# A change to a kernel

A Trainium2 kernel in raw Bass. Each change is traced through the code before it is run; then its result is given, and at the end why.

## The inputs

From the reference program:

~~~python
kernel_name = 'mk_flamingo_gated_d1_seqx_r2_0bf9e9'
~~~

The reference program's inputs, by name, type and shape:

~~~text
x: float32 [16, 256, 1024]
ctx_512: float32 [16, 256, 256]
g_xattn: float32 [1]
g_ffn: float32 [1]
L0_ffn_w_cls: float32 [64, 1024]
L0_ffn_bias: float32 [64]
L0_ffn_w_gate_up: float32 [32, 1024, 1024]
L0_ffn_w_down: float32 [32, 512, 1024]
~~~

## The kernel

This version passes the check below. Parts that the changes do not touch are left out, as marked.

~~~python
from contextlib import ExitStack
import concourse.bass as bass
from concourse import mybir
F32 = mybir.dt.float32
F16 = mybir.dt.float16
I32 = mybir.dt.int32
U32 = mybir.dt.uint32
ALU = mybir.AluOpType
ACT = mybir.ActivationFunctionType
AXX = mybir.AxisListType.X
P = 128
D = 32
G = 4
KV = 8
NH = G * KV
S = 256
T2 = S // P
H = NH * D
KB = H // P
NROUTED = 32
NALL = 64
TOPK = 8
CAP = 512
CT = CAP // P
FF = 512
FB = FF // P
# ... lines 27 to 29 left out
XS_SCALE = 64.0
C_SCALE = 16.0
W_SCALE = 256.0
A_SCALE = 32.0
M_SCALE = 32768.0
P_LOG = 12
# ... lines 36 to 42 stand in the diff
    def add(self, instruction):
        instruction.then_inc(self.sem, 1)
        self.n += 1
        return self.base + self.n
    def wait(self, value=None):
# ... lines 48 to 50 left out
def gated_block_kernel(nc, x, ctx_512, g_xattn, g_ffn, w_cls, bias, w_gate_up, w_down, out, nb=16, ne=NROUTED):
    ntok = nb * S
# ... lines 53 to 56 left out
    gu_v = w_gate_up.rearrange("e (k p) (h f) -> e p k h f", p=P, h=2)
    dn_v = w_down.rearrange("e (k p) h -> e p k h", p=P)
    pairs = nc.dram_tensor("pairs", [ntok, 2 * H], F16).ap()
    lists = nc.dram_tensor("lists", [NROUTED * CAP, 2], I32).ap()
    pairs_v = pairs.rearrange("(b t p) h -> b p t h", p=P, t=T2)
    lists_v = lists.rearrange("(e c p) w -> e p c w", p=P, c=CT)
    lists_all = lists.rearrange("(p a) w -> p (a w)", p=P)
    with ExitStack() as whole:
        stack = [whole]
        def sb(name, shape, dt=F32):
            return stack[-1].enter_context(nc.sbuf_tensor(name, shape, dt))
        def sem(name):
            return whole.enter_context(nc.semaphore(name))
        psum = whole.enter_context(nc.psum_tensor("psum", [P, 8, 512], F32))
        ident = sb("ident", [P, P], F16)
        spare = sb("spare", [P, 4])
        filled = sb("filled", [1, NROUTED], I32)
# ... lines 74 to 92 stand in the diff
        xs = sb("xs", [P, T2, 2, H], F16)
        xt = sb("xt", [P, 2, T2, KB, P], F16)
        wc = sb("wc", [P, KB, 2, NALL], F16)
        stats = sb("stats", [P, 2, T2, 2, 6])
# ... lines 97 to 102 left out
        recip = sb("recip", [P, T2, G])
# ... lines 104 to 108 left out
        tri = sb("tri", [P, P], F16)
        ones = sb("ones", [P, P], F16)
# ... lines 111 to 122 left out
        topi = sb("topi", [P, T2, TOPK], U32)
        topf = sb("topf", [P, T2, TOPK])
        left = sb("left", [P, T2, NALL])
        mask = sb("mask", [P, T2, NALL], F16)
# ... lines 127 to 138 left out
        dest = sb("dest", [P, T2 * TOPK], I32)
        entry = sb("entry", [P, T2 * TOPK, 2], I32)
        wcraw = at[0:NALL, 0].rearrange("p h d -> p (h d)")
        wcpair = phi[0:NALL, 0:2, :]
# ... lines 143 to 150 stand in the diff
        sg = sb("sg", [P, 2, CAP])
        a32 = sb("a32", [P, 2, CAP])
        apair = sb("apair", [P, 2, FB, CAP], F16)
        ys = sb("ys", [P, CT, H])
        ps_s = psum[:, 0:2, :]
        ps_t = psum[:, 2:6, :].rearrange("p (r b) n -> p r (b n)", r=2)
        ps_v = psum[:, 6, 0:T2 * G * 33].rearrange("p (t g d) -> p t g d", t=T2, g=G)
        ps_x = psum[:, 7, :]
        ps_x16 = psum[:, 7, :].bitcast(F16)
        ps_gu = psum[:, 0:4, :].rearrange("p (r h) n -> p r h n", r=2)
        ps_y = psum[:, 4:6, :]
        ps_g16 = [psum[:, 6, :].bitcast(F16), psum[:, 7, :].bitcast(F16)]
        small_in = sem("small_in")
        x1_in, cx_in, xr_in = sem("x1_in"), sem("cx_in"), sem("xr_in")
# ... lines 165 to 171 stand in the diff
        consts = sem("consts")
        dve_order = sem("dve_order")
        pool_order = sem("pool_order")
        setup_dve = sem("setup_dve")
        setup_act = sem("setup_act")
# ... lines 177 to 190 left out
        t_full, t_free = sem("t_full"), sem("t_free")
# ... lines 192 to 201 left out
        wpair_hi, wpair_lo = sem("wpair_hi"), sem("wpair_lo")
        gt_full, gt_free = sem("gt_full"), sem("gt_free")
        gu_full = sem("gu_full")
        sg_ready, a32_ready = sem("sg_ready"), sem("a32_ready")
        ahi_ready, alo_ready = sem("ahi_ready"), sem("alo_ready")
        y_full, y_free = sem("y_full"), sem("y_free")
        def on(b, lag):
            return not isinstance(b, int) or 0 <= b + lag < nb
        def at_step(b, n):
            return isinstance(b, int) and b == n
        def fills_of(step):
            lag = {"K": 1, "Q": 1, "M": 1, "X": -2, "L": -2, "C": -2}
            return [f for f in FILLS if on(step, {"M1": 0, "X0": -1}.get(f, lag[f[0]]))]
        def nth_fill(step, name):
            if isinstance(step, int):
                return sum(len(fills_of(i)) for i in range(-2, step)) + fills_of(step).index(name) + 1
            return nth_fill(2, name) + len(FILLS) * (step - 2)
# ... lines 219 to 224 left out
        def nth_norm1(b):
            return 2 * b - 2 + (max(0, 3 - b) if isinstance(b, int) else 0)
        def nth_norm2(b):
            return 2 * b + 5 - (max(0, b + 4 - nb) if isinstance(b, int) else 0)
        def loops(eng, step):
            for b in range(-2, 3):
                step(b, b % 2)
            with eng.Fori(0, (nb - 6) // 2) as i:
                step(2 * i + 3, 1)
                step(2 * i + 4, 0)
            for b in range(nb - 3, nb + 3):
                step(b, b % 2)
        def is_first(b):
            return isinstance(b, int) and b == 0
        def loops2(eng, step):
            step(0, 0, False)
            with eng.Fori(0, (ne - 2) // 2) as i:
                step(2 * i + 1, 1, False)
                step(2 * i + 2, 0, False)
            step(ne - 1, 1, True)
        block = whole.enter_context(nc.Block())
        @block.sync
        def _(sp):
            sp.dma_start(gates[:, 0:1], g_xattn.rearrange("(a b) -> a b", a=1).to_broadcast([P, 1])).then_inc(small_in, 16)
            sp.dma_start(gates[:, 1:2], g_ffn.rearrange("(a b) -> a b", a=1).to_broadcast([P, 1])).then_inc(small_in, 16)
            sp.dma_start(bias_b[:], bias.rearrange("(a b) -> a b", a=1).to_broadcast([P, NALL])).then_inc(small_in, 16)
            sp.dma_start(wcraw, w_cls).then_inc(small_in, 16)
            sp.wait_ge(consts, 1)
            sp.dma_start(lists_all, empty[:].rearrange("p a w -> p (a w)")).then_inc(lists_set, 16)
            def load_a(b):
                if not is_first(b):
                    sp.wait_ge(qlo_ready, 2 * b)
                    sp.wait_ge(kd_ready, b)
                sp.dma_start(x1[:], x_v[b]).then_inc(x1_in, 16)
                sp.dma_start(cx[:], c_v[b].rearrange("p t (k d) -> p t k d", d=D)).then_inc(cx_in, 16)
            def maxima_rows(b, par, hf):
                sp.wait_ge(x_free, fill_m(b, hf))
                hs = hf * NH // 2
                for part in range(2):
                    sp.dma_start(qs[96 + part:97 + part, par, hs:hs + NH // 2, :],
                                 mrow[16 * part:16 * part + 16, hf, :]).then_inc(mrow_in[hf], 16)
            def load_r(b):
                if not is_first(b):
                    sp.wait_ge(x2_ready, b)
                sp.dma_start(xr[:], x_v[b]).then_inc(xr_in, 16)
            def store_x2(b):
                sp.wait_ge(x2_ready, b + 1)
                sp.dma_start(o_v[b], x2[:]).then_inc(x2_out, 16)
            def store_pairs(b):
                sp.wait_ge(xs_ready, b + 1)
                sp.dma_start(pairs_v[b], xs[:].rearrange("p t a h -> p t (a h)")).then_inc(pairs_out, 16)
            def step(b, par):
                if on(b, 2):
                    load_a(b + 2)
                if on(b, 0):
                    maxima_rows(b, par, 1)
                if on(b, -1):
                    store_x2(b - 1)
                if on(b, 0):
                    load_r(b)
                if on(b, 1):
                    maxima_rows(b + 1, 1 - par, 0)
                if on(b, -1):
# ... lines 288 to 308 stand in the diff
                sp.dma_start(slots[:, par], lists_v[e]).then_inc(slots_in[par], 16)
            loops(sp, step)
            sp.wait_ge(lists_out, 16 * T2 * TOPK * nb)
            sp.wait_ge(stage1, 4)
            sp.wait_ge(x2_out, 16 * nb)
            sp.wait_ge(pairs_out, 16 * nb)
            get_slots(0, 0)
# ... lines 316 to 325 stand in the diff
        @block.gpsimd
        def _(pool):
            def const(ins):
                ins.then_inc(pool_order, 1)
# ... lines 330 to 332 left out
            const(pool.iota(empty[:], pattern=[[0, NROUTED * CT], [0, 2]], base=int(NO_SLOT), channel_multiplier=0))
            pool.memset(ident[:], 0.0).then_inc(consts, 1)
            pool.wait_ge(consts, 1)
            const(pool.affine_select(out=ident[:], in_=ident[:], compare_op=ALU.not_equal, fill=1.0, base=0,
# ... lines 337 to 351 left out
            const(pool.memset(ks[96:98, :, :, :], M_SCALE))
# ... lines 353 to 355 left out
            def carry_wait(n):
                pool.wait_ge(pool_order, n0 + n)
                pool.tensor_tensor(spare[:, 2:3], spare[:, 3:4], spare[:, 3:4], ALU.mult).then_inc(pool_order, 1)
# ... lines 359 to 370 left out
            def low_probs(b, kv):
                for tt in range(2):
                    if tt == 0 and kv % 2 == 0:
                        continue
                    u = 2 * kv + tt
                    pool.wait_ge(phi_dve if tt == 0 else phi_act, 8 * b + kv + 1)
                    if not (is_first(b) and kv < 4):
                        pool.wait_ge(v_full, 8 * b + kv - 3)
                    pool.tensor_tensor(plo[:, u % 8], prob[:, u % 4], phi[:, u % 8], ALU.subtract).then_inc(plo_pool, 1)
            def scatter(b, n0, n1):
                if n0 == 0:
                    if is_first(b):
                        pool.wait_ge(lists_set, 16)
                    pool.wait_ge(entry_ready, b + 1)
                    carry_wait(b)
                for n in range(n0, min(n1, T2 * TOPK)):
                    pool.indirect_dma_start(
                        out=lists, out_offset=bass.IndirectOffsetOnAxis(ap=dest[:, n:n + 1].bitcast(U32), axis=0),
                        in_=entry[:, n, :], in_offset=None, bounds_check=NROUTED * CAP - 1,
                        oob_is_err=False).then_inc(lists_out, 16)
            def step(b, par):
                for kv in range(KV):
                    if on(b, 0):
                        low_probs(b, kv)
                    if kv == 0 and on(b, 2):
                        norm1(b + 2)
                    if kv == 3 and on(b, -1):
                        norm2(b - 1)
                    if kv in (2, 4) and on(b, 2):
                        low_q(b + 2, par, kv // 4)
                    if on(b, -3):
                        scatter(b - 3, 3 * kv, 3 * kv + 3)
            loops(pool, step)
            pool.wait_ge(lists_out, 16 * T2 * TOPK * nb)
            pool.memset(slots[:], 0).then_inc(stage1, 1)
            pool.wait_ge(stage1, 4)
            pool.wait_ge(pairs_out, 16 * nb)
            pool.wait_ge(x2_out, 16 * nb)
            pool.memset(xg[:], 0.0).then_inc(pool_order, 1)
            n0 += nb + 1
            pool.wait_ge(pool_order, n0)
            def gather(e, par):
                pool.wait_ge(slots_in[par], 8 * e + 16 if par == 0 else 8 * (e + 1))
                if not is_first(e):
                    pool.wait_ge(gt_full, 8 * e)
                carry_wait(0 if is_first(e) else (CT + 1) * (e - 1) + 1)
                for c in range(CT):
                    pool.indirect_dma_start(
                        out=xg[:, c].rearrange("p a h -> p (a h)"), out_offset=None, in_=pairs,
                        in_offset=bass.IndirectOffsetOnAxis(ap=slots[:, par, c, 0:1].bitcast(U32), axis=0),
                        bounds_check=ntok - 1, oob_is_err=False).then_inc(gathered, 16)
            def add(e, par, last):
                if not is_first(e):
                    pool.wait_ge(added, 16 * CT * e)
                for c in range(CT):
                    pool.wait_ge(y_free, 8 * e + 5 + c)
                    carry_wait((CT + 1) * e + c + (2 if not last else 1))
                    pool.indirect_dma_start(
                        out=o_rows, out_offset=bass.IndirectOffsetOnAxis(ap=slots[:, par, c, 0:1].bitcast(U32), axis=0),
                        in_=ys[:, c, :], in_offset=None, bounds_check=ntok - 1, oob_is_err=False,
                        compute_op=ALU.add).then_inc(added, 16)
            def step2(e, par, last):
                if not last:
                    gather(e + 1, 1 - par)
                add(e, par, last)
            gather(0, 0)
            loops2(pool, step2)
            pool.wait_ge(added, 16 * CT * ne)
        @block.scalar
        def _(act):
            act.wait_ge(small_in, 64)
            act.activation(tgate[:], gates[:], ACT.Tanh).then_inc(setup_act, 1)
            act.activation(wcpair[:, 0, :], wcraw, ACT.Copy, scale=W_SCALE).then_inc(setup_act, 1)
            act.wait_ge(consts, 2)
            def hi_q(b, par, t):
                if t == 0:
                    act.wait_ge(nmr_ready, nth_norm1(b))
                    if not (isinstance(b, int) and b < 2):
                        act.wait_ge(x_full, of_p(b - 2, "Q7"))
                for c in range(2):
                    act.activation(qd[:, par, t, :, c, :], x1[:, t].rearrange("p (h d) -> p h d", d=D), ACT.Identity,
                                   scale=rstd[:, 0, t:t + 1], bias=nmr[:, 0, t:t + 1]).then_inc(qhi_ready, 1)
            def hi_k(b):
                act.wait_ge(cx_in, 16 * (b + 1))
                if not is_first(b):
                    act.wait_ge(x_full, of_p(b - 1, "K1"))
                    act.wait_ge(vd_ready, b)
                for c in (0, 2):
                    act.activation(kd[:, :, :, c * D:(c + 1) * D], cx[:], ACT.Copy, scale=C_SCALE).then_inc(khi_ready, 1)
            def hi_x(b):
                act.wait_ge(nmr_ready, nth_norm2(b))
                if not is_first(b):
                    act.wait_ge(x_full, of_r(b - 1, "X3"))
                    act.wait_ge(pairs_out, 16 * b)
                for t in range(T2):
                    act.activation(xs[:, t, 0, :], x2[:, t], ACT.Identity, scale=rstd[:, 1, t:t + 1],
                                   bias=nmr[:, 1, t:t + 1]).then_inc(xhi_ready, 1)
            def k_stack(b, par, u):
                act.wait_ge(x_full, of_p(b, f"K{u}"))
                act.activation(ks[0:96, par, 4 * u:4 * u + 4, :].rearrange("p k s -> p (k s)"), ps_x16[0:96, :],
                               ACT.Copy).then_inc(x_free, 1)
            def q_stack(b, par, kv):
                act.wait_ge(x_full, of_p(b, f"Q{kv}"))
                act.activation(qs[0:96, par, G * kv:G * kv + G, :].rearrange("p k s -> p (k s)"), ps_x16[0:96, :],
                               ACT.Copy).then_inc(x_free, 1)
            def m_rows(b, hf):
                act.wait_ge(x_full, fill_m(b, hf))
                if not is_first(b):
                    act.wait_ge(mrow_in[hf], 32 * b)
                act.activation(mrow[:, hf, :], ps_x16[0:32, 0:S], ACT.Copy).then_inc(x_free, 1)
            def x_stack(b, u):
                act.wait_ge(x_full, of_r(b, f"X{u}"))
                act.activation(xt[:, u % 2, u // 2].rearrange("p k s -> p (k s)"), ps_x16[:, :],
                               ACT.Copy).then_inc(x_free, 1)
            def router_exp(b):
                act.wait_ge(lneg_ready, b + 1)
                for t in range(T2):
                    act.activation(lexp[:, t], lg[:, t], ACT.Exp, bias=lneg[:, t:t + 1],
                                   scale=1.0 / (XS_SCALE * W_SCALE)).then_inc(lexp_ready, 1)
# ... lines 490 to 493 left out
            def exps(b, kv):
                for tt in range(2):
                    u = 2 * kv + tt
                    act.wait_ge(t_full, 16 * b + u + 1)
                    if not (is_first(b) and kv < 2):
                        act.wait_ge(*(low_done(b, kv - 2, tt) if kv >= 2 else low_done(b - 1, kv + KV - 2, tt)))
                    act.activation(prob[:, u % 4], ps_t[:, tt], ACT.Exp, bias=pbias[:],
                                   scale=1.0 / (XS_SCALE * C_SCALE * float(D) ** 0.5)).then_inc(t_free, 1)
            def high_probs(b, kv):
                u = 2 * kv + 1
                act.wait_ge(t_free, 16 * b + u + 1)
                if not (is_first(b) and kv < 4):
# ... lines 506 to 522 stand in the diff
                        k_stack(b + 1, 1 - par, kv // 3)
                    if on(b, 0):
                        exps(b, kv)
                    if on(b, 1):
                        q_stack(b + 1, 1 - par, kv)
                    if on(b, 0):
                        high_probs(b, kv)
                    if kv == 1 and on(b, 0):
                        m_rows(b, 1)
                    if kv < 3 and on(b, -2):
                        x_stack(b - 2, kv + 1)
                    if kv in (1, 2) and on(b, 2):
                        hi_q(b + 2, par, kv - 1)
                    if kv == 4 and on(b, -2):
                        router_exp(b - 2)
                    if kv == 4 and on(b, -1):
                        hi_x(b - 1)
                    if kv == 4 and on(b, 2):
                        hi_k(b + 2)
                    if kv == 5 and on(b, 1):
# ... lines 543 to 549 stand in the diff
            act.activation(tgate[:, 0:1], pbias[:], ACT.Copy).then_inc(stage1, 1)
            act.wait_ge(stage1, 4)
            def silu(e, j):
                n = FB * e + j
                act.wait_ge(gu_full, 2 * n + 1)
                if not (isinstance(n, int) and n < 2):
                    act.wait_ge(a32_ready, n - 1)
                act.activation(sg[:, j % 2], ps_gu[:, j % 2, 0], ACT.Silu, scale=1.0 / (XS_SCALE * W_SCALE)).then_inc(sg_ready, 1)
            def act_hi(e, j):
                n = FB * e + j
                act.wait_ge(a32_ready, n + 1)
                if not is_first(e) and j == 0:
                    act.wait_ge(y_full, 8 * e)
                act.activation(apair[:, 0, j], a32[:, j % 2], ACT.Copy).then_inc(ahi_ready, 1)
            def y_out(e, par, m):
                n, c = m // CT, m % CT
                act.wait_ge(y_full, 8 * e + m + 1)
                if not is_first(e) and n == 0 and c == 0:
                    act.wait_ge(added, 16 * CT * e)
                act.activation(ys[:, c, n * 512:(n + 1) * 512], ps_y[:, m % 2], ACT.Copy,
                               scale=slots[:, par, c, 1:2].bitcast(F32)).then_inc(y_free, 1)
# ... lines 571 to 586 stand in the diff
            setup = Tally(dve, dve_order)
            def link(ins, tally):
                tally.add(ins)
                tally.wait()
            dve.wait_ge(setup_act, 2)
            dve.tensor_scalar(tg_at[:], tgate[:, 0:1], 1.0 / C_SCALE, None, ALU.mult).then_inc(setup_dve, 1)
            dve.tensor_scalar(tg_ff[:], tgate[:, 1:2], ROUTE_SCALE / (A_SCALE * W_SCALE), None, ALU.mult).then_inc(setup_dve, 1)
            dve.scalar_tensor_tensor(out=wcpair[:, 1, :], in0=wcraw, scalar=W_SCALE, in1=wcpair[:, 0, :],
                                     op0=ALU.mult, op1=ALU.subtract).then_inc(setup_dve, 1)
            for u in range(2):
                dve.wait_ge(wc_t, u + 1)
                dve.tensor_copy(wc[:, :, u, :], ps_x16[:, 0:KB * NALL].rearrange("p (k e) -> p k e", k=KB)).then_inc(setup_dve, 1)
            dve.wait_ge(consts, 2)
            dve.wait_ge(setup_dve, 5)
            def carry_wait(tally):
                tally.add(dve.memset(spare[:, 0:1], 0.0))
            def norm_stats(src, which, tally):
# ... lines 604 to 607 left out
                carry_wait(tally)
# ... lines 609 to 611 left out
                scale = XS_SCALE ** -2
                dve.tensor_scalar(veps[:, which], mv[:, which, :, 1], scale, LN_EPS * scale, ALU.mult, ALU.add).then_inc(var_ready, 1)
# ... lines 614 to 625 left out
            def stats_q(b, tally):
                dve.wait_ge(x1_in, 16 * (b + 1))
                norm_stats(x1, 0, tally)
            def apply_q(b, tally):
                if not is_first(b):
                    dve.wait_ge(qlo_ready, 2 * b)
                norm_shift(0, nth_norm1(b))
                norm_apply(x1, 0, nth_norm1(b), tally)
# ... lines 634 to 639 left out
            def keep_k(b, par):
                dve.wait_ge(kd_ready, b + 1)
                if not (isinstance(b, int) and b < 2):
                    dve.wait_ge(v_full, 8 * (b - 1))
                dve.tensor_copy(vd[:, par].rearrange("p t k d -> p (t k d)"), kd[:].rearrange("p t k d -> p (t k d)")).then_inc(vd_ready, 1)
            def maxima(b, kv, t):
                for pr in range(2):
                    n = 32 * b + 4 * kv + 2 * t + pr
                    dve.wait_ge(s_full, n + 1)
                    if kv % 4 == 0 and t == 0 and pr == 0 and not is_first(b):
                        dve.wait_ge(mpair_ready, 2 * b + kv // 4 - 1)
                    h = G * kv + 2 * pr
                    dve.tensor_reduce(mx[:, t, h:h + 2], ps_s[:, pr].rearrange("p (h s) -> p h s", h=2),
                                      AXX, ALU.max).then_inc(s_free, 1)
            def max_pairs(b, hf, tally):
                dve.wait_ge(s_free, 32 * b + 16 * (hf + 1))
                if not is_first(b):
# ... lines 657 to 661 left out
            def high_probs(b, kv):
                u = 2 * kv
                dve.wait_ge(t_free, 16 * b + u + 1)
                if not (is_first(b) and kv < 4):
                    dve.wait_ge(v_full, 8 * b + kv - 3)
                dve.tensor_copy(phi[:, u % 8], prob[:, u % 4]).then_inc(phi_dve, 1)
            def low_probs(b, kv):
                u = 2 * kv
                dve.wait_ge(phi_dve, 8 * b + kv + 1)
                dve.tensor_tensor(plo[:, u % 8], prob[:, u % 4], phi[:, u % 8], ALU.subtract).then_inc(plo_dve, 1)
            def heads_out(b, kv, tally):
                dve.wait_ge(v_full, 8 * b + kv + 1)
                link(dve.reciprocal(recip[:], ps_v[:, :, :, D]), tally)
                dve.tensor_tensor(at[:, :, G * kv:G * kv + G, :], ps_v[:, :, :, 0:D],
                                  recip[:].unsqueeze(3).to_broadcast([P, T2, G, D]), ALU.mult).then_inc(v_free, 1)
            def residual(b, tally):
                dve.wait_ge(xr_in, 16 * (b + 1))
                dve.wait_ge(v_free, 8 * (b + 1))
                if not is_first(b):
# ... lines 681 to 687 left out
            def low_x(b, tally):
                dve.wait_ge(qlo_ready, 2 * min(b + 4, nb) if isinstance(b, int) else 2 * (b + 4))
# ... lines 690 to 699 left out
            def router_a(b, tally):
# ... lines 701 to 705 left out
                dve.tensor_scalar(lneg[:], lmax[:], -1.0 / (XS_SCALE * W_SCALE), None, ALU.mult).then_inc(lneg_ready, 1)
            def router_b(b, tally):
# ... lines 708 to 712 left out
                carry_wait(tally)
# ... lines 714 to 716 left out
                carry_wait(tally)
# ... lines 718 to 739 left out
            def router_c(b, tally):
# ... lines 741 to 752 left out
                if not is_first(b):
# ... lines 754 to 757 left out
                dve.tensor_scalar(token[:], token[:], float(S), None, ALU.add).then_inc(entry_ready, 1)
# ... lines 759 to 761 left out
                return (N_A * on(b, 2) + N_PAIRS * (on(b, 0) + on(b, 1)) + N_OUT * (3 * on(b, -1) + 5 * on(b, 0))
                        + N_R1 * on(b, -1) + N_R2 * on(b, -2))
            def orders(b):
                if isinstance(b, int):
# ... lines 766 to 775 stand in the diff
                def scored(kv, t):
                    if kv == 0 and on(b, 0):
                        maxima(b, KV - 1, t)
                    if kv > 0 and on(b, 1):
                        maxima(b + 1, kv - 1, t)
                for kv in range(KV):
                    scored(kv, 0)
                    if kv < 3 and on(b, -1):
                        heads_out(b - 1, kv + 5, tally)
                    if kv >= 3 and on(b, 0):
                        heads_out(b, kv - 3, tally)
                    if on(b, 0):
                        high_probs(b, kv)
                        if kv % 2 == 0:
                            low_probs(b, kv)
                    scored(kv, 1)
                    if kv == 0 and on(b, 0):
                        max_pairs(b, 1, tally)
                    if kv == 0 and on(b, 2):
                        stats_q(b + 2, tally)
                    if kv == 1 and on(b, 2):
                        apply_q(b + 2, tally)
                    if kv == 2 and on(b, -1):
                        residual(b - 1, tally)
                    if kv == 3 and on(b, -2):
                        router_a(b - 2, tally)
                    if kv == 3 and on(b, 1):
                        keep_k(b + 1, 1 - par)
                    if kv == 4 and on(b, -1):
                        norm_shift(1, nth_norm2(b - 1))
                    if kv == 4 and on(b, 1):
                        max_pairs(b + 1, 0, tally)
                    if kv == 5 and on(b, -2):
                        router_b(b - 2, tally)
                    if kv == 5 and on(b, 2):
                        low_k(b + 2)
                    if kv == 6 and on(b, -1):
# ... lines 813 to 819 stand in the diff
            dve.wait_ge(x_free, of_r(nb - 1, "C"))
            dve.tensor_copy(filled[:], carry[0:1, :]).then_inc(stage1, 1)
            dve.wait_ge(stage1, 4)
            def take_t(e, par, u):
                c, part = u // 2, u % 2
                dve.wait_ge(gt_full, 8 * e + u + 1)
                dve.tensor_copy(xgt[:, par, part, :, c * P:(c + 1) * P],
                                ps_g16[u % 2].rearrange("p (k t) -> p k t", k=KB)).then_inc(gt_free, 1)
            def gate_up(e, j):
                n = FB * e + j
                dve.wait_ge(gu_full, 2 * n + 2)
                dve.wait_ge(sg_ready, n + 1)
                if not (isinstance(n, int) and n < 2):
                    dve.wait_ge(alo_ready, n - 1)
                dve.scalar_tensor_tensor(out=a32[:, j % 2], in0=ps_gu[:, j % 2, 1],
                                         scalar=A_SCALE / (XS_SCALE * W_SCALE), in1=sg[:, j % 2],
                                         op0=ALU.mult, op1=ALU.mult).then_inc(a32_ready, 1)
            def act_lo(e, j):
                n = FB * e + j
                dve.wait_ge(ahi_ready, n + 1)
# ... lines 840 to 854 stand in the diff
        @block.tensor
        def _(pe):
            pe.wait_ge(consts, 2)
            pe.wait_ge(setup_act, 2)
            pe.wait_ge(setup_dve, 3)
            for u in range(2):
                if u:
                    pe.wait_ge(setup_dve, 4)
                for k in range(KB):
                    mm = pe.transpose(ps_x16[:, k * NALL:(k + 1) * NALL], wcpair[:, u, k * P:(k + 1) * P], ident[0:NALL, 0:NALL])
                mm.then_inc(wc_t, 1)
            pe.wait_ge(setup_dve, 5)
            def take_bank(n):
                if not (isinstance(n, int) and n == 1):
                    pe.wait_ge(x_free, n - 1)
            def k_transpose(b, u):
                pe.wait_ge(kd_ready, b + 1)
                take_bank(of_p(b, f"K{u}"))
                for k in range(4):
                    for t in range(T2):
                        mm = pe.transpose(ps_x16[0:96, k * S + t * P:k * S + (t + 1) * P], kd[:, t, 4 * u + k, 0:96], ident[:])
                mm.then_inc(x_full, 1)
            def q_transpose(b, par, kv):
# ... lines 878 to 880 left out
                for g in range(G):
                    for t in range(T2):
                        mm = pe.transpose(ps_x16[0:96, g * S + t * P:g * S + (t + 1) * P],
                                          qd[:, par, t, G * kv + g].rearrange("p c d -> p (c d)"), ident[:])
                mm.then_inc(x_full, 1)
            def m_transpose(b, hf):
                pe.wait_ge(mpair_ready, 2 * b + hf + 1)
                take_bank(fill_m(b, hf))
                for t in range(T2):
                    mm = pe.transpose(ps_x16[0:32, t * P:(t + 1) * P], mpair[:, hf, t].rearrange("p a h -> p (a h)"), ident[:])
                mm.then_inc(x_full, 1)
            def scores(b, par, kv, t):
                if t == 0:
                    pe.wait_ge(x_free, of_p(b, f"Q{kv}"))
                for pr in range(2):
                    n = 32 * b + 4 * kv + 2 * t + pr
                    if not (isinstance(n, int) and n < 2):
                        pe.wait_ge(s_free, n - 1)
                    for i in range(2):
                        h = G * kv + 2 * pr + i
                        mm = pe.matmul(ps_s[:, pr, i * S:(i + 1) * S], qs[0:96, par, h, t * P:(t + 1) * P],
                                       ks[0:96, par, kv, :], start=True, stop=True)
                    mm.then_inc(s_full, 1)
            def scores_t(b, par, kv):
                if kv % 4 == 0:
                    pe.wait_ge(mrow_in[kv // 4], 32 * (b + 1))
                for tt in range(2):
                    n = 16 * b + 2 * kv + tt
                    if not (isinstance(n, int) and n < 2):
                        pe.wait_ge(t_free, n - 1)
                    for pr in range(2):
                        h = G * kv + 2 * pr
                        mm = pe.matmul(ps_t[:, tt, 512 * pr:512 * pr + 512], ks[0:98, par, kv, tt * P:(tt + 1) * P],
                                       qs[0:98, par, h:h + 2, :], start=True, stop=True)
                    mm.then_inc(t_full, 1)
            def values(b, par, kv):
# ... lines 917 to 922 left out
                if not (isinstance(n, int) and n == 0):
                    pe.wait_ge(v_free, n)
                for t in range(T2):
                    for g in range(G):
                        c0 = g * S + t * P
                        for tt in range(2):
                            r = (2 * kv + tt) % 8
                            pe.matmul(ps_v[:, t, g, :], phi[:, r, c0:c0 + P], vd[:, par, tt, kv, 64:97],
                                      start=(tt == 0), stop=False)
                            pe.matmul(ps_v[:, t, g, 0:D], phi[:, r, c0:c0 + P], vd[:, par, tt, kv, D:2 * D],
                                      start=False, stop=False)
                            mm = pe.matmul(ps_v[:, t, g, :], plo[:, r, c0:c0 + P], vd[:, par, tt, kv, 64:97],
                                           start=False, stop=(tt == 1))
                mm.then_inc(v_full, 1)
            def x_transpose(b, u):
# ... lines 938 to 940 left out
                for k in range(KB):
                    mm = pe.transpose(ps_x16[:, k * P:(k + 1) * P], xs[:, u // 2, u % 2, k * P:(k + 1) * P], ident[:])
                mm.then_inc(x_full, 1)
            def logits(b):
                pe.wait_ge(x_free, of_r(b, "X3"))
                take_bank(of_r(b, "L"))
                for t in range(T2):
                    for part in range(2):
                        for k in range(KB):
                            mm = pe.matmul(ps_x[:, t * 2 * NALL:(t + 1) * 2 * NALL], xt[:, part, t, k, :],
                                           wc[:, k].rearrange("p a e -> p (a e)"), start=(part == 0 and k == 0),
                                           stop=(part == 1 and k == KB - 1))
                mm.then_inc(x_full, 1)
# ... lines 954 to 963 left out
            def step(b, par):
                def scored(kv, t):
                    if kv == 0 and on(b, 0):
                        scores(b, par, KV - 1, t)
                    if kv > 0 and on(b, 1):
                        scores(b + 1, 1 - par, kv - 1, t)
                for kv in range(KV):
                    if kv in (0, 3) and on(b, 1):
                        k_transpose(b + 1, kv // 3)
                    if on(b, 0):
                        scores_t(b, par, kv)
                    scored(kv, 0)
                    if on(b, 1):
                        q_transpose(b + 1, 1 - par, kv)
                    if kv == 0 and on(b, -2):
                        x_transpose(b - 2, 1)
                    if kv < 2 and on(b, -1):
                        values(b - 1, 1 - par, kv + KV - 2)
                    if kv >= 2 and on(b, 0):
                        values(b, par, kv - 2)
                    if kv == 1 and on(b, 0):
                        m_transpose(b, 1)
                    if kv in (1, 2) and on(b, -2):
                        x_transpose(b - 2, kv + 1)
                    if kv == 3 and on(b, -2):
                        logits(b - 2)
                    if kv == 5 and on(b, 1):
                        m_transpose(b + 1, 0)
                    if kv == 7 and on(b, -1):
                        x_transpose(b - 1, 0)
                    scored(kv, 1)
                    if kv == 7 and on(b, -2):
                        counts(b - 2)
            loops(pe, step)
            pe.wait_ge(x_free, of_r(nb - 1, "C"))
            pe.transpose(ps_x16[0:32, 0:P], ident[:, 0:32], ident[:]).then_inc(stage1, 1)
            pe.wait_ge(stage1, 4)
            def t_rows(e, us):
                for u in us:
                    c, part = u // 2, u % 2
                    if u == 0:
                        pe.wait_ge(gathered, 16 * CT * (e + 1))
                    n = 8 * e + u
                    if not (isinstance(n, int) and n < 2):
                        pe.wait_ge(gt_free, n - 1)
                    for k in range(KB):
                        mm = pe.transpose(ps_g16[u % 2][:, k * P:(k + 1) * P], xg[:, c, part, k * P:(k + 1) * P], ident[:])
                    mm.then_inc(gt_full, 1)
            TERMS = ((0, 0), (0, 1), (1, 0))
            def up(e, par, j, nt):
                n = FB * e + j
# ... lines 1015 to 1021 stand in the diff
                            mm = pe.matmul(ps_gu[:, j % 2, h, 0:nt * P], w[:, a, k, h, :], xgt[:, par, c, k, 0:nt * P],
                                           start=(k == 0 and (a, c) == (0, 0)), stop=(k == KB - 1 and a == 1))
                    mm.then_inc(gu_full, 1)
            def down(e, n2, nt):
# ... lines 1026 to 1045 stand in the diff
                if not last:
                    t_rows(e + 1, range(8))
                for n2 in range(2):
                    down(e, n2, nt)
            def step2(e, par, last):
                if is_first(e):
                    products(e, par, last, CT)
                    return
                n = pe.value_load(filled[0:1, bass.ds(e, 1)], min_val=0, max_val=ntok)
                with pe.If(n < 2 * P + 1):
                    with pe.If(n < P + 1):
                        products(e, par, last, 1)
                    with pe.Else():
                        products(e, par, last, 2)
                with pe.Else():
                    with pe.If(n < 3 * P + 1):
                        products(e, par, last, 3)
                    with pe.Else():
                        products(e, par, last, 4)
            t_rows(0, range(8))
            pe.wait_ge(gt_free, 8)
            loops2(pe, step2)
_INS = ['x', 'ctx_512', 'g_xattn', 'g_ffn', 'L0_ffn_w_cls', 'L0_ffn_bias', 'L0_ffn_w_gate_up', 'L0_ffn_w_down']
_OUTS = [((16, 256, 1024), 'float32')]
def kernel(**inputs):
    import numpy as _np
    import concourse.bacc as _bacc
    from concourse import mybir as _mybir
# ... lines 1074 to 1086 left out
~~~

## The check

Each version is built for the chip and then run in the instruction-level simulator with its race detector on. The run must end, and the outputs must be finite and agree with the reference within bounds. A version can fail by a data race, a semaphore race, a deadlock, NaN or inf, wrong values, a read of memory that it has not written, or a refusal by the build. The simulator fills memory that was never written with NaN and refuses most reads of bytes that still belong to an earlier tile. The race detector takes semaphore waits and drains, with what follows from them, as order. Queue order serves between TensorE's matmuls and transposes, except in the row-tile case below; on another engine it does not order a compute instruction's write after an earlier compute instruction's read, whatever the distance. It also counts as data races, when nothing orders them, two engines on one PSUM bank and 32-partition quadrant, reads included; two matmuls from different row tiles of one tiling mode into one bank and quadrant; and two Pool instructions in which different Q7 cores both read or both write the same 16 partitions, the cores being counted from each operand's start partition. A wait on an engine's compute instruction covers its earlier compute instructions. Most reads of SBUF or PSUM bytes last written under another tensor's name are refused, padding included.

## Change 1, to the kernel above

~~~diff
--- before.py
+++ after.py
@@ -36,7 +36,7 @@
 NO_SLOT = float(1 << 20)
 FILLS = ["K0", "Q0", "X1", "Q1", "M1", "X2", "Q2", "X3", "K1", "Q3", "L", "Q4", "Q5", "M0", "Q6", "Q7", "X0", "C"]
 CHUNKS = FB + 2
-WRING = 3
+AHEAD = 4
 class Tally:
     def __init__(self, engine, sem, base=0):
         self.engine, self.sem, self.base, self.n = engine, sem, base, 0
@@ -74,19 +74,19 @@
         first = ExitStack()
         stack.append(first)
         qd = sb("qd", [P, 2, T2, NH, 3, D], F16)
+        x1 = sb("x1", [P, T2, H])
         qs = sb("qs", [98, 2, NH, S], F16)
-        x1 = sb("x1", [P, T2, H])
+        ks = sb("ks", [98, 2, KV, S], F16)
+        prob = sb("prob", [P, 4, G * S])
+        phi = sb("phi", [P, 8, G * S], F16)
         xr = sb("xr", [P, T2, H])
         xn = sb("xn", [P, T2, H])
         cx = sb("cx", [P, T2, KV, D])
         kd = sb("kd", [P, T2, KV, 98], F16)
         vd = sb("vd", [P, 2, T2, KV, 98], F16)
-        ks = sb("ks", [98, 2, KV, S], F16)
         mx = sb("mx", [P, T2, NH])
         mpair = sb("mpair", [P, 2, T2, 2, NH // 2], F16)
         mrow = sb("mrow", [32, 2, S], F16)
-        prob = sb("prob", [P, 4, G * S])
-        phi = sb("phi", [P, 8, G * S], F16)
         plo = sb("plo", [P, 8, G * S], F16)
         at = sb("at", [P, T2, NH, D])
         x2 = sb("x2", [P, T2, H])
@@ -143,8 +143,8 @@
         empty = sb("empty", [P, NROUTED * CT, 2], I32)
         stack.pop()
         first.close()
-        wraw = sb("wraw", [P, WRING, 2048])
-        wpair = sb("wpair", [P, WRING, 2, 2048], F16)
+        wraw = sb("wraw", [P, CHUNKS, 2048])
+        wpair = sb("wpair", [P, CHUNKS, 2, 2048], F16)
         xg = sb("xg", [P, CT, 2, H], F16)
         xgt = sb("xgt", [P, 2, 2, KB, CAP], F16)
         slots = sb("slots", [P, 2, CT, 2], I32)
@@ -165,7 +165,7 @@
         mrow_in = [sem("mrow_in0"), sem("mrow_in1")]
         x2_out, pairs_out = sem("x2_out"), sem("pairs_out")
         lists_set, lists_out = sem("lists_set"), sem("lists_out")
-        w_in = [sem(f"w_in{i}") for i in range(WRING)]
+        w_in = [sem(f"w_in{i}") for i in range(CHUNKS)]
         slots_in = [sem("slots_in0"), sem("slots_in1")]
         gathered = sem("gathered")
         added = sem("added")
@@ -288,21 +288,23 @@
                     store_pairs(b - 1)
                 if at_step(b, nb - 1):
                     sp.wait_ge(x_full, of_p(nb - 1, "Q7"))
-                    for i in range(WRING):
+                    for i in range(4):
+                        weights(0, i)
+                if at_step(b, nb):
+                    sp.wait_ge(t_full, 16 * nb)
+                    for i in range(4, CHUNKS):
                         weights(0, i)
             def weights(e, i):
-                r = i % WRING
-                n = CHUNKS * e + i
-                if not (isinstance(n, int) and n < WRING):
-                    sp.wait_ge(wpair_lo, n - WRING + 1)
+                if not is_first(e):
+                    sp.wait_ge(wpair_lo, CHUNKS * (e - 1) + i + 1)
                 if i < FB:
                     for h in range(2):
-                        sp.dma_start(wraw[:, r, :].rearrange("p (k h f) -> p k h f", k=KB, h=2)[:, :, h, :],
-                                     gu_v[e][:, :, h, i * P:(i + 1) * P]).then_inc(w_in[r], 16)
+                        sp.dma_start(wraw[:, i, :].rearrange("p (k h f) -> p k h f", k=KB, h=2)[:, :, h, :],
+                                     gu_v[e][:, :, h, i * P:(i + 1) * P]).then_inc(w_in[i], 16)
                 else:
                     for h in range(2):
-                        sp.dma_start(wraw[:, r, h * 1024:(h + 1) * 1024].rearrange("p (k f) -> p k f", k=FB // 2),
-                                     dn_v[e][:, 2 * h:2 * h + 2, (i - FB) * 512:(i - FB + 1) * 512]).then_inc(w_in[r], 16)
+                        sp.dma_start(wraw[:, i, h * 1024:(h + 1) * 1024].rearrange("p (k f) -> p k f", k=FB // 2),
+                                     dn_v[e][:, 2 * h:2 * h + 2, (i - FB) * 512:(i - FB + 1) * 512]).then_inc(w_in[i], 16)
             def get_slots(e, par):
                 if not (isinstance(e, int) and e < 2):
                     sp.wait_ge(added, 16 * CT * (e - 1))
@@ -316,10 +318,7 @@
             def step2(e, par, last):
                 if not last:
                     get_slots(e + 1, 1 - par)
-                for i in range(WRING, CHUNKS):
-                    weights(e, i)
-                if not last:
-                    for i in range(WRING):
+                    for i in range(CHUNKS):
                         weights(e + 1, i)
             loops2(sp, step2)
             sp.wait_ge(added, 16 * CT * ne)
@@ -506,17 +505,13 @@
                     act.wait_ge(v_full, 8 * b + kv - 3)
                 act.activation(phi[:, u % 8], prob[:, u % 4], ACT.Copy).then_inc(phi_act, 1)
             def split_hi(e, i):
-                n = CHUNKS * e + i
-                r = i % WRING
-                act.wait_ge(w_in[r], 32 * (2 * e + i // WRING + 1))
-                if i >= WRING:
-                    act.wait_ge(gu_full, 2 * (FB * e + i - WRING + 1))
-                elif not is_first(e):
-                    if i == 0:
-                        act.wait_ge(gu_full, 2 * FB * e)
+                act.wait_ge(w_in[i], 32 * (e + 1))
+                if not is_first(e):
+                    if i < FB:
+                        act.wait_ge(gu_full, 2 * (FB * (e - 1) + i + 1))
                     else:
-                        act.wait_ge(y_full, 8 * e - 8 + 4 * i)
-                act.activation(wpair[:, r, 0], wraw[:, r], ACT.Copy, scale=W_SCALE).then_inc(wpair_hi, 1)
+                        act.wait_ge(y_full, 8 * (e - 1) + 4 * (i - FB + 1))
+                act.activation(wpair[:, i, 0], wraw[:, i], ACT.Copy, scale=W_SCALE).then_inc(wpair_hi, 1)
             def step(b, par):
                 for kv in range(KV):
                     if kv in (0, 3) and on(b, 1):
@@ -543,7 +538,7 @@
                         m_rows(b + 1, 0)
                     if kv == 7 and on(b, -1):
                         x_stack(b - 1, 0)
-                    if kv in (4, 5) and at_step(b, nb):
+                    if kv >= 4 and at_step(b, nb):
                         split_hi(0, kv - 4)
             loops(act, step)
             act.wait_ge(lexp_ready, 2 * nb)
@@ -571,16 +566,16 @@
             def step2(e, par, last):
                 act.wait_ge(slots_in[par], 8 * e + 16 if par == 0 else 8 * (e + 1))
                 for j in range(FB):
-                    if j + 2 < CHUNKS:
-                        split_hi(e, j + 2)
                     silu(e, j)
                     act_hi(e, j)
+                    if AHEAD + j < CHUNKS:
+                        split_hi(e, AHEAD + j)
+                    elif not last:
+                        split_hi(e + 1, AHEAD + j - CHUNKS)
                 for m in range(8):
-                    if m == 0 and not last:
-                        split_hi(e + 1, 0)
-                    if m == 4 and not last:
-                        split_hi(e + 1, 1)
                     y_out(e, par, m)
+                    if m in (1, 5) and not last:
+                        split_hi(e + 1, 2 + m // 4)
             loops2(act, step2)
         @block.vector
         def _(dve):
@@ -766,10 +761,8 @@
                     return sum(own(i) for i in range(-2, b))
                 return orders(3) + own(3) * (b - 3)
             def split_lo(e, i):
-                n = CHUNKS * e + i
-                r = i % WRING
-                dve.wait_ge(wpair_hi, n + 1)
-                dve.scalar_tensor_tensor(out=wpair[:, r, 1], in0=wraw[:, r], scalar=W_SCALE, in1=wpair[:, r, 0],
+                dve.wait_ge(wpair_hi, CHUNKS * e + i + 1)
+                dve.scalar_tensor_tensor(out=wpair[:, i, 1], in0=wraw[:, i], scalar=W_SCALE, in1=wpair[:, i, 0],
                                          op0=ALU.mult, op1=ALU.subtract).then_inc(wpair_lo, 1)
             def step(b, par):
                 tally = Tally(dve, dve_order, orders(b))
@@ -813,7 +806,7 @@
                         low_x(b - 1, tally)
                     if kv == 7 and on(b, -2):
                         router_c(b - 2, tally)
-                    if kv in (4, 5) and at_step(b, nb):
+                    if kv >= 4 and at_step(b, nb):
                         split_lo(0, kv - 4)
                 tally.close(own(b))
             loops(dve, step)
@@ -840,15 +833,17 @@
                 dve.tensor_tensor(apair[:, 1, j], a32[:, j % 2], apair[:, 0, j], ALU.subtract).then_inc(alo_ready, 1)
             def step2(e, par, last):
                 for j in range(FB):
-                    if j + 2 < CHUNKS:
-                        split_lo(e, j + 2)
                     gate_up(e, j)
                     act_lo(e, j)
+                    if AHEAD + j < CHUNKS:
+                        split_lo(e, AHEAD + j)
+                    elif not last:
+                        split_lo(e + 1, AHEAD + j - CHUNKS)
                 if not last:
                     for u in range(8):
                         take_t(e + 1, 1 - par, u)
-                    split_lo(e + 1, 0)
-                    split_lo(e + 1, 1)
+                    split_lo(e + 1, 2)
+                    split_lo(e + 1, 3)
             for u in range(8):
                 take_t(0, 0, u)
             loops2(dve, step2)
@@ -1015,7 +1010,7 @@
                 pe.wait_ge(wpair_lo, CHUNKS * e + j + 1)
                 if not (isinstance(n, int) and n < 2):
                     pe.wait_ge(a32_ready, n - 1)
-                w = wpair[:, j % WRING].rearrange("p a (k h f) -> p a k h f", k=KB, h=2)
+                w = wpair[:, j].rearrange("p a (k h f) -> p a k h f", k=KB, h=2)
                 for h in range(2):
                     for k in range(KB):
                         for a, c in TERMS:
@@ -1026,20 +1021,17 @@
                 i = FB + n2
                 pe.wait_ge(wpair_lo, CHUNKS * e + i + 1)
                 pe.wait_ge(alo_ready, FB * (e + 1))
-                w = wpair[:, i % WRING].rearrange("p a (k h) -> p a k h", k=FB)
-                for c in range(CT):
+                w = wpair[:, i].rearrange("p a (k h) -> p a k h", k=FB)
+                for c in range(nt):
                     m = CT * n2 + c
                     n = 8 * e + m
                     if not (isinstance(n, int) and n < 2):
                         pe.wait_ge(y_free, n - 1)
-                    if c >= nt:
-                        pe.matmul(ps_y[:, m % 2, 0:2], ident[:], ident[:, 0:2], start=True, stop=True).then_inc(y_full, 1)
-                        continue
                     for k in range(FB):
                         for a, o in ((0, 0), (1, 0), (0, 1)):
                             mm = pe.matmul(ps_y[:, m % 2], apair[:, o, k, c * P:(c + 1) * P], w[:, a, k, :],
                                            start=(k == 0 and (a, o) == (0, 0)), stop=(k == FB - 1 and o == 1))
-                    mm.then_inc(y_full, 1)
+                    mm.then_inc(y_full, 1 if c < nt - 1 else 1 + CT - nt)
             def products(e, par, last, nt):
                 for j in range(FB):
                     up(e, par, j, nt)
~~~

### Trace

1. Diff by hunk:
 - `WRING = 3` becomes `AHEAD = 4`, a lead over six chunks.
 - Stage-one order: `x1` follows `qd`, and `ks`, `prob`, `phi` follow `qs`.
 - `wraw`, `wpair`: six slots. `w_in`: six semaphores.
 - SP: `weights(0, 0..3)` at step nb-1, 4 and 5 at step nb after `t_full`; the reload wait and `step2` change.
 - ACT `split_hi`: new waits and places. DVE `split_lo`: new places.
 - PE: `wpair[:, j]`, `wpair[:, i]`; `down` drops the filler matmuls, and the last real one increments `y_full` by `1 + CT - nt`.

2. Overlay, in bytes per partition from the start of `first`.
 - Stage one: `qd` 0–24576, `x1` –32768, `qs` –65536 (16384 per parity), `ks` –73728, `prob` –90112 (4096 per slot), `phi` –106496, `xr` –114688, `xn` –122880, `cx` –124928, `kd` –128064, `vd` –134336, `mx` –134592, `mpair` –134848, `mrow` –135872, `plo` –152256, `at` –160448, `x2` –168640, `xs` –176832, `xt` –185024.
 - Stage two: `wraw` 0–49152, `wpair` –98304, `xg` –114688, `xgt` –147456, `slots` –147520, `sg` –151616, `a32` –155712, `apair` –163904, `ys` –180288. This ends below the stage-one tensors, so stage two does not set the peak.

3. `weights(0, 0..3)` write over `qd` and `x1`. Can a reader remain? SP waits `x_full` for Q7 of block 15, the last reading of `qd`. `x1` is read by `hi_q` and the DVE norm, whose products feed those transposes. The waits at the head of `q_transpose` are left out, but the old `load_a` reuses `x1` on `qlo_ready` and `kd_ready`, which agrees. No later block loads `x1`.

4. Chunks 4 and 5 write 32768–49152, exactly `qs` parity 0. SP waits `t_full >= 16 * nb` = 256, the last `scores_t` of block 15. All `scores` precede it in PE order, and the `maxima_rows` DMAs precede it through `mrow_in`. Nothing in SP's earlier part of step nb depends on these chunks, so no cycle arises.

5. At step nb, kv 4..7, ACT writes the high halves of `wpair` 0..3: 0 and 1 over `qs` parity 1, 2 over `ks`, 3 over `prob` slot 0. ACT's `exps(15, 7)` waited `t_full` 256, which closes `qs` and `ks`. Is `prob` slot 0 free? Its last use is u=12, read by DVE in `high_probs(15, 6)` and `low_probs(15, 6)` at step 15. ACT's `hi_x(15)` at kv 4 waits `nmr_ready >= 32` (35 - 3). That norm follows `residual(15)` on DVE in step 16, so those reads are covered.

6. DVE's low half of chunk 3 lies over `prob` slot 1, u=13, read by ACT and Pool. `heads_out(15, 7)` at step 16, kv 2 waits `v_full` 128. The PE `values(15, 6)` behind it consume Pool's `plo` for u=13, and Pool waited `phi_act`. Closed.

7. `slots` now lies in `plo` slot 5, and Pool's `memset(slots[:], 0)` comes before its `stage1` wait. Could PE still read that slot? The last reader is `values(15, 6)`. Pool waits all `lists_out`; its scatters waited `entry_ready` 16, signalled by DVE after it had waited `v_full` 128. Ordered.

8. `wpair` 4 and 5, over `prob` 2,3 and `phi` 0..3, are split after `stage1` 4, hence after all four engines' stage-one reads. `xg` is cleared after that barrier too. `apair` and `ys` overlap `x2` and `xs`, which store DMAs read. Pool waits `pairs_out` and `x2_out` before gathering, and the chain `gathered`, `gt_full`, `gt_free`, `gu_full` reaches ACT before those writes.

9. Split order must be 0..5 per expert on both engines. Step 0 gives (0,4), (0,5), (1,0), (1,1), then (1,2), (1,3); expert 15 repeats it; the last expert gives only 4 and 5. So `wpair_hi` and `wpair_lo` reach 6e+i+1 for chunk i as the waits read them.

10. Reuse for e=1: SP waits `wpair_lo >= i + 1`, so both engines are finished with `wraw[i]`. Each `w_in[i]` receives two DMAs of 16, and the wait is 32, then 64; the next pair is issued only after consumption, so full counts cannot mix. ACT waits `gu_full` 2, 4, 6, 8 for chunks 0..3, and `y_full` 4 and 8 for chunks 4 and 5, each past PE's last reading of the slot. DVE's low write follows `wpair_hi` and inherits this.

11. Is there a cycle? ACT needs `w_in[0]` for e+1 after `act_hi(e, 2)`. SP first waits `added` 64e, that is `add(e-1)`, which needs expert e-1's `y_free`. DVE runs `take_t(e+1)` before `split_lo(e+1, 2)`; ACT gives that half after `y_out(e, 1)`, which needs `down(e)` after `t_rows(e+1)`, whose `gt_free` DVE has by then supplied. No engine waits on its own later work.

12. `down` with nt=1: m=0 writes bank 4 and raises `y_full` by 4 on completion. ACT runs `y_out` for m=0..3, reading banks 4,5,4,5. PE's m=4 waits `y_free >= 8e+3`, so only the m=3 read, of bank 5, may be outstanding while bank 4 is written. Next expert's m=0 waits 8e+7, leaving only m=7 in bank 5. With nt=2, m=5 waits 8e+4; with nt=3, m=2 waits 8e+1 and ACT's extra read is bank 5. No bank is shared at once.

13. Are the extra reads of unwritten data? Expert 0 runs `products(e, par, last, CT)`, filling both banks under `psum`. Later extra tiles read finite old sums. Their rows hold `NO_SLOT`, whose bits as F32 are a tiny scale, and `bounds_check=ntok - 1` drops them. The old filler wrote two columns only, so no needed value came from it.

14. Is an increment of up to 4 on a matmul legal? The Trainium skill's overview says compute semaphores go by 1, the usual pattern; whether a larger one is refused is not stated. `y_full` has one incrementing engine, its waits are `>=`, and the total per expert stays 8. This remains the uncertain point.

15. Forecast: no fault is found. The riskiest access is ACT's chunk 3 write over `prob` slot 0, closed by `act.wait_ge(nmr_ready, nth_norm2(b))`. The multi-count increment leaves a small chance of a refusal. A pass is expected.

Verdict before the run: it passes the check (chance of passing: 85 in 100).

### Result

The version failed with a data race.

~~~text
RaceCondition: Single-core race (core 0)
READ(xgt) without proper synchronization with prior op WRITE(xgt) which is DVE instruction #2133, but this READ is only synchronized with DVE instructions through #2132.
Prior Instruction I-5858 : DVE TensorCopy wait:S[gt_full]>=15 out=[dt.float16@xgt_set+8576:[[16384, 128], [512, 8], [1, 128]]] in=[dt.float16@psum_set+6144:[[8192, 128], [1, 1024]]]  update:S[gt_free]++1
Current Instruction I-14097 :  PE Matmult wait:S[a32_ready]>=R[PE_tmp_14094] out=[dt.float32@psum_set:[[4096, 128], [1, 512]]] in=[dt.float16@xgt_set+8192:[[16384, 128], [1, 512]], dt.float16@wpair_set:[[24576, 128], [1, 128]]] start_tensor_calc=True stop_tensor_calc=False tile_size=(128, 128) tile_position=(0, 0) 
~~~

## Trying a fix

The current `PE` matmul is `up(1, 1, 0, 4)`: it starts at xgt+8192, parity 1, and reads 512 columns. The prior DVE copy waits `gt_full` 15 and writes at +8576: `take_t(1, 1, 6)`, column 384, which raises `gt_free` to 15. In `t_rows(1)`, the last wait is `gt_free` 14, so u=6 and u=7 are uncovered. `up` waits `wpair_lo` 7. Formerly `split_lo(e + 1, 0)` followed all `take_t(e + 1)`, so that count carried the order. The change puts `split_lo(e + 1, AHEAD + j - CHUNKS)` at j=2, ahead of the copies. PE must wait for `gt_free` 8(e+1) before expert e's products. `step2`, before `value_load`, serves all four branches and keeps the early splits; expert 0 has `pe.wait_ge(gt_free, 8)`.

~~~diff
--- before.py
+++ after.py
@@ -1044,4 +1044,5 @@
                     products(e, par, last, CT)
                     return
+                pe.wait_ge(gt_free, 8 * (e + 1))
                 n = pe.value_load(filled[0:1, bass.ds(e, 1)], min_val=0, max_val=ntok)
                 with pe.If(n < 2 * P + 1):
~~~

The count 8(e+1) is reached only by `take_t(e, par, 7)`, so every column of both parts is in place before `up`. The matching `t_rows(e)` stands in the previous expert's `products`, and DVE's copies need nothing PE does later, so no cycle is added. Later `gt_free` increments follow PE's next transposes, hence this wait. The remaining risk is a second fault first met in later experts, such as the short `down` branches; their bank counts appear sound. Chance of passing: 88 in 100.

The patched version passed the check.

The pass confirms that the one added wait cures the race: each product now follows its expert's copies, and the six slots, early splits and shortened `down` stay. Only the branch with nt=4 reads the columns of the last two copies. The shorter branches read at most columns 0 to 383, which the last `gt_free` wait of `t_rows(e)`, for 8e+6, already covers, so there the new wait asks for more copies than the products read. Standing before `pe.value_load`, it also holds back that load and the branch, which do not read `xgt`. Which of the shorter `down` branches ran is not shown, and the patched version was not run on a chip.

## Why change 1 failed

The rule is the checker's: a wait on an engine's compute instruction covers its earlier compute instructions, and none issued after it. Before the change chunk 0's low half was the later instruction, so its count protected `xgt` without naming it.

The Trainium skill's architecture page calls unsynchronised access by parallel engines a real hazard. A chip could read stale `xgt`, although the `down` work in between makes that unlikely (not run).

The trace in hindsight. Step 9's counts are right, but it stopped at them. It listed the new order of the splits and checked only that `wpair_hi` and `wpair_lo` reach the right counts. A correct count does not by itself keep all the order the wait had supplied. Listing the waits of `up` for e=1, j=0 (`wpair_lo` >= 7, `a32_ready` >= 3) beside the last `gt_free` wait would have shown the gap.

Step 11 came close: it followed `take_t` and `gt_free`, but for a cycle only, and did not ask who waits for the last two copies. Step 10 checked the reuse of `wraw` and `wpair`, and no step checked the reads of `xgt`. Step 15 was therefore false in its conclusion: there was a fault to find, and the riskiest access was PE's read of `xgt`, not ACT's write over `prob` slot 0.

Step 14's doubt about the larger increment did not decide the case: the patched version keeps `1 + CT - nt` and was not refused by the build.

To carry over. When a change moves a semaphore-raising instruction earlier on its engine, list the other reads and writes that used to precede it there. Check that each consumer waiting on that semaphore still has order after those it conflicts with, among them writes of bytes that it reads or overwrites, reads of bytes that it overwrites, and accesses to a PSUM bank and 32-partition quadrant that it also uses, the last copies of a double-buffered sequence included.
